# A change to a kernel

A Trainium2 kernel in Tile for eight cores. Each change is traced through the code before it is run; then its result is given, and at the end why.

## The inputs

From the reference program:

~~~python
kernel_name = 'mk_sandwich_d1_jaxref_r4_c7c149'
~~~

The reference program's inputs, by name, type and shape, before any split over the cores:

~~~text
L0_attn_x: bfloat16 [2, 4096, 256]
L0_attn_rms_w: bfloat16 [256]
L0_attn_W_in: bfloat16 [256, 1024]
L0_attn_conv_w: bfloat16 [512, 1, 4]
L0_attn_conv_b: bfloat16 [512]
L0_attn_W_x: bfloat16 [512, 544]
L0_attn_W_dt: bfloat16 [512, 512]
L0_attn_A_log: bfloat16 [512, 16]
L0_attn_W_out: bfloat16 [512, 256]
L0_ffn_router_w1: bfloat16 [256, 128]
L0_ffn_router_w2: bfloat16 [128, 16]
L0_ffn_w1: bfloat16 [16, 256, 512]
L0_ffn_w2: bfloat16 [16, 256, 512]
L0_ffn_w3: bfloat16 [16, 512, 256]
~~~

## The kernel

This version passes the check below. Parts that the changes do not touch are left out, as marked.

~~~python
import numpy as np
import concourse.bass as bass
from concourse import mybir
from concourse.kernels.custom_comms.mesh import tile_mesh_allgather_device, tile_mesh_alltoall_device
BF = mybir.dt.bfloat16
F = mybir.dt.float32
U32 = mybir.dt.uint32
AL = mybir.AluOpType
ACT = mybir.ActivationFunctionType
# ... lines 10 to 20 stand in the diff
def _tables():
    p = np.arange(128)
    e, R, s = p // 64, (p // 8) % 8, p % 8
    b = R // 4
    L = p // 32
    same = (L[:, None] == L[None, :])
    tri = same & (p[:, None] < p[None, :])
    spread = np.zeros((128, 128))
    spread[0:4, :] = (np.arange(4)[:, None] == L[None, :])
    k = np.array([[i for i in range(NP) if OF[i] <= 128 * s_ < OF[i] + NS[i]][0] for s_ in range(8)])[s]
    of, n = np.array(OF)[k], np.array(NS)[k]
    cst = np.zeros((128, 8), np.float32)
    cst[:, 0] = 8 * of + R * n + (128 * s - of)
    cst[:, 1] = b * 4096 + 4 * of + (R % 4) * n + (128 * s - of)
    cst[:, 2] = L * 64
    cst[:, 3] = L * 64 + 64
    mats = np.concatenate([np.eye(128), same, tri, spread], 1).astype(np.float32)
    r = np.arange(8)
    pc = np.zeros((8, 40), np.float32)
    pc[:, 0] = (r % 4 != 0)
    for c in range(8):
        for R_ in range(8):
            for e_ in range(2):
                for mine in range(2):
                    pc[c, 8 + (R_ * 2 + e_) * 2 + mine] = (R_, e_) < (c, mine)
    return cst, mats, pc
def kernel(tc, ins, outs):
    nc = tc.nc
    V, S, P, T = nc.vector, nc.scalar, nc.gpsimd, nc.tensor
    I = {k.replace("L0_attn_", "").replace("L0_ffn_", ""): v for k, v in ins.items()}
    out = outs[0]
    cst_np, mats_np, pc_np = _tables()
    cst_d = nc.inline_tensor(cst_np, name="cst_tab")
    mats_d = nc.inline_tensor(mats_np, name="mats_tab")
    pc_d = nc.inline_tensor(pc_np, name="pc_tab")
    pid = nc.sync.partition_id()
    bq = nc.s_assert_within(pid >> 2, 0, 1)
    base1 = nc.sync.snap(pid * 128 + bq * 3584)
    hoff = nc.s_assert_within(nc.sync.snap(pid * 128 + bq * 3584 - ((pid + 7) >> 3) * 3), 0, 8000)
    xf = I["x"][:, :, :].rearrange("b t d -> (b t) d")
    with tc.sbuf_pool(name="c", bufs=1) as C, tc.tile_pool(name="ps", bufs=1, space=bass.MemoryType.PSUM) as PS, \
         tc.tile_pool(name="dr", bufs=1, space=bass.MemoryType.DRAM) as D, \
         tc.sbuf_pool(name="sm", bufs=1) as SM:
# ... lines 64 to 86 stand in the diff
        rmsw = C.tile([128, 2], BF, name="rmsw")
        nc.sync.dma_start(rmsw[:], I["rms_w"][:].rearrange("(k p) -> p k", p=128))
        pc = C.tile([128, 40], F, name="pc")
        nc.sync.dma_start(pc[:], pc_d[bass.ds(pid, 1), :].to_broadcast([128, 40]))
        nc.sync.dma_start(cw[:], I["conv_w"][:, :, :].rearrange("(j p) o k -> p j (o k)", p=128))
        base2 = nc.sync.snap(pid * 256 + bq * 3072)
        def piece_base(k):
            return (base1 if NS[k] == 128 else base2) + 4 * OF[k]
        def load_x(k):
            o, n = OF[k] // 128, NS[k]
            nc.sync.dma_start(xa[:, o:o + n // 128], xf[bass.ds(piece_base(k), n), :].rearrange("(h p) d -> p h d", p=128))
        cb = C.tile([128, 4], BF, name="cb")
        nc.sync.dma_start(cb[:], I["conv_b"][:].rearrange("(j p) -> p j", p=128))
        load_x(1)
        for k in range(1, NP):
            nc.sync.dma_start(xh[3 * k - 3:3 * k, 1], xf[bass.ds(piece_base(k) - 3, 3), :])
        nc.sync.dma_start(wbc[:], I["W_x"][:, 512:544].rearrange("(j p) m -> p j m", p=128))
        ala = C.tile([64, 16], BF, name="ala")
        for j in range(4):
            o = nc.sync.snap(pid * 16 + j * 128)
            nc.sync.dma_start(ala[16 * j:16 * j + 16, :], I["A_log"][:, :][bass.ds(o, 16), :])
        for k in range(2, NP):
            load_x(k)
        wout = C.tile([128, 4, 256], BF, name="wout")
        rw1 = C.tile([128, 2, 128], BF, name="rw1")
        rw2 = C.tile([128, 16], BF, name="rw2")
        cst = C.tile([128, 8], F, name="cst")
        def late_loads():
            nc.sync.dma_start(wout[:], I["W_out"][:, :].rearrange("(j p) m -> p j m", p=128))
            nc.sync.dma_start(rw1[:], I["router_w1"][:, :].rearrange("(k p) m -> p k m", p=128))
            nc.sync.dma_start(rw2[:], I["router_w2"][:, :])
            nc.sync.dma_start(cst[:], cst_d[:, :])
        negh = C.tile([128, 16], F, name="negh")
        V.memset(negh[:], -0.5)
        mv = C.tile([128, 10, 2], F, name="mv")
        V.memset(mv[:], 1.0)
        rr = C.tile([128, 10], F, name="rr")
        ss = C.tile([128, 10], F, name="ss")
        nm = C.tile([128, 10], F, name="nm")
        sel = C.tile([128, 2, 8, 128], BF, name="sel")
        sel1 = C.tile([64, 8, 8], F, name="sel1")
        nA = C.tile([128, 8], F, name="nA")
        ysel = C.tile([128, 8, 2, 128], BF, name="ysel")
        nmask = C.tile([128, 16], F, name="nmask")
        V.memset(sel[:], 0.0)
        V.memset(ysel[:], 0.0)
        P.memset(sel1[:], 1.0)
        P.affine_select(sel1[:], sel1[:], pattern=[[-8, 8], [-1, 8]], compare_op=AL.is_equal, fill=0.0, base=0, channel_multiplier=1)
        P.memset(nmask[:], 1.0)
        P.affine_select(nmask[:], nmask[:], pattern=[[-8, 16]], compare_op=AL.is_ge, fill=0.0, base=0, channel_multiplier=1)
        P.affine_select(nmask[:], nmask[:], pattern=[[8, 16]], compare_op=AL.is_ge, fill=0.0, base=7, channel_multiplier=-1)
        V.tensor_copy(sel[0:64, 0].rearrange("c j (n d) -> c j n d", d=8), sel1[:].unsqueeze(2).to_broadcast([64, 8, 16, 8]))
        identb = C.tile([128, 128], BF, name="identb")
        V.tensor_copy(identb[:], ident)
        V.tensor_copy(sel[64:128, 1], sel[0:64, 0])
        def bn(dst, src, n):
            st = SM.tile([128, 6], F, name="st", tag="st", bufs=6)
            V.bn_stats(st[:n], src)
            V.bn_aggr(dst, st[:n])
        def col(i):
            return i + 1 if i else 0
        va = SM.tile([128, 10], F, name="va")
        def scales(c0, n):
            v_, m_ = va[:, c0:c0 + n], mv[:, c0:c0 + n, 1]
            r_, s_ = rr[:, c0:c0 + n], ss[:, c0:c0 + n]
            V.tensor_scalar(v_, m_, EPS, None, AL.add)
            P.tensor_tensor(r_, v_, negh[:, 0:n], AL.pow)
            yield
            V.tensor_tensor(v_, r_, r_, AL.mult)
            V.tensor_tensor(v_, v_, m_, AL.mult)
            V.tensor_scalar(v_, v_, EPS, None, AL.add)
            P.tensor_tensor(v_, v_, negh[:, 0:n], AL.pow)
            yield
            V.tensor_tensor(s_, v_, r_, AL.mult)
            V.scalar_tensor_tensor(nm[:, c0:c0 + n], mv[:, c0:c0 + n, 0], -1.0, s_, AL.mult, AL.mult)
        cwf = C.tile([128, 4, 4], F, name="cwf")
        rmsf = C.tile([128, 2], F, name="rmsf")
        rmsm = C.tile([128, 2], F, name="rmsm")
        cbf = C.tile([128, 4], F, name="cbf")
        diag = C.tile([128, 4, 4, 128], BF, name="diag")
# ... lines 167 to 181 stand in the diff
        bn(mv[:, 0, :], xa[:, 0, :], 128)
        bn(mv[0:3, 1, :], xh[0:3, 0], 3)
        g = scales(0, 2)
        next(g)
        V.tensor_copy(rmsf[:], rmsw[:])
        V.tensor_scalar(rmsm[:], rmsf[:], pc[:, 0:1], None, AL.mult)
        next(g)
        V.tensor_copy(cwf[:], cw[:])
# ... lines 190 to 209 stand in the diff
            for j in range(8):
                T.matmul(pa[:, j, :], sel[0:64, 0, j, :], ala[:], start=True, stop=True)
            am = C.tile([128, 8, 16], F, name="am")
            V.tensor_tensor(am[:], pa[:], nmask[:].unsqueeze(1).to_broadcast([128, 8, 16]), AL.mult)
            V.tensor_reduce(nA[:], am[:], AX.X, AL.add)
            pt = PS.tile([128, 8, 64], BF, name="pt", tag="mb", bufs=1)
            for j in range(8):
                T.transpose(pt[:, j, :], sel[0:64, 0, j, :], identb[0:64, 0:64])
            V.tensor_copy(ysel[:, :, 0, 0:64], pt[:])
            V.tensor_copy(ysel[:, :, 1, 64:128], pt[:])
        hlast = C.tile([128, 8, 2], BF, name="hlast")
        lg = C.tile([16, 1024], F, name="lg")
        xalld = D.tile([8192, 256], BF, name="xalld")
        outf = out[:, :, :].rearrange("b t d -> (b t) d")
        st_ = {}
        def front(k):
            n, i0 = NS[k], OF[k] // 128
            nt = n // 128
            first = k == 0
            xn = W.tile([128, nt, 256], F, name="xn", tag="xn", bufs=2)
            for h in range(nt):
                c = col(i0 + h)
                if first:
# ... lines 233 to 260 stand in the diff
                m = 0
                for xx in (xhi, xlo):
                    for kt in range(2):
                        T.matmul(dst, win[:, kt, j * 128:j * 128 + 128], xx[:, kt, lo:hi], start=(m == 0), stop=(m == 3))
                        m += 1
            def pre(j):
                pm = mm("pm")
                w_in(pm[:, 0:n + 3], j, 0, n + 3)
                return pm
            def hi_(j, pm):
                S.copy(ph_[:, j, 0:n + 3], pm[:, 0:n + 3])
            def lo_(j, pm):
                V.tensor_tensor(pl_[:, j, 0:n + 3], pm[:, 0:n + 3], ph_[:, j, 0:n + 3], AL.subtract)
            def conv(jj):
                pm = mm("cv")
                for j2 in range(2):
                    j = jj * 2 + j2
                    m = 0
                    for xx in (ph_, pl_):
                        for t in range(4):
                            T.matmul(pm[:, j2 * n:j2 * n + n], diag[:, j, t, :], xx[:, j, t:t + n], start=(m == 0), stop=(m == 7))
                            m += 1
                return pm
            def silu(jj, pm):
                for j2 in range(2):
                    j = jj * 2 + j2
                    S.activation(xs[:, j, :], pm[:, j2 * n:j2 * n + n], ACT.Silu, bias=cbf[:, j:j + 1])
            def split(jj):
                j = slice(2 * jj, 2 * jj + 2)
                (V if first else P).tensor_tensor(xsl[:, j, :], xs[:, j, :], xsh[:, j, :], AL.subtract)
            def xshc(jj):
                j = slice(2 * jj, 2 * jj + 2)
                (V.tensor_copy if first else S.copy)(xsh[:, j, :], xs[:, j, :])
            def res(jj):
                pm = mm("rs")
# ... lines 296 to 303 stand in the diff
                    j = jj * 2 + j2
                    m = 0
                    for xx in (xsh, xsl):
                        for kt in range(4):
                            T.matmul(pm[:, j2 * n:j2 * n + n], wc[:, kt, j * 128:j * 128 + 128], xx[:, kt, :], start=(m == 0), stop=(m == 7))
                            m += 1
                return pm
            def dta(jj, pm):
# ... lines 312 to 354 stand in the diff
                for kt in range(4):
# ... lines 356 to 384 stand in the diff
            n = NS[k]
            bd, bcd = st_[k]
            bb = W.tile([128, 8 * n], BF, name="bb", tag="bb", bufs=2)
            cc = W.tile([128, 8 * n], BF, name="cc", tag="cc", bufs=2)
            dts = W.tile([128, 4 * n], BF, name="dts", tag="dts", bufs=2)
            for b in range(2):
                nc.sync.dma_start(dts[64 * b:64 * b + 64, :], bd[0, :, 4 * b:4 * b + 4].rearrange("c r t -> c (r t)"))
            nc.sync.dma_start(bb[:], bcd[0:16].rearrange("n r t -> n (r t)").unsqueeze(1).to_broadcast([16, 8, 8 * n]))
            kk[k] = (bb, cc, dts)
        def load_cc(k):
            n = NS[k]
            nc.sync.dma_start(kk[k][1][:], st_[k][1][16:32].rearrange("n r t -> n (r t)").unsqueeze(1).to_broadcast([16, 8, 8 * n]))
        def load_dx(s):
            k, j = s
# ... lines 399 to 405 stand in the diff
                load_cc(k)
# ... lines 407 to 421 stand in the diff
        def scan(s, b):
# ... lines 423 to 429 stand in the diff
            k, j = s
            if k < NP - 1:
# ... lines 432 to 438 stand in the diff
            L = 4 * NS[k]
            if j == 0:
                st_["yp", k] = [PS.tile([128, 512], F, name=f"yp{b}", tag=f"yp{b}", bufs=1) for b in range(2)]
            yp = st_["yp", k]
            nq = L // 512
            for b in range(2):
                for q in range(nq):
                    T.matmul(yp[b][:], ysel[:, j, q, :], hcs[s][:, b * L + q * 512:b * L + q * 512 + 512],
                             start=(j == 0 and q == 0), stop=(j == 7 and q == nq - 1))
        def ycopy(k):
            n = NS[k]
            y64 = W.tile([64, 8, n], F, name="y64", tag="y64", bufs=1)
            w = 512 // n
            for b in range(2):
                for q in range(4 * n // 512):
                    r = 4 * b + w * q
                    S.copy(y64[:, r:r + w, :], st_["yp", k][b][64 * q:64 * q + 64, :].rearrange("p (a t) -> p a t", a=w))
            st_["y64", k] = y64
        def ysend(k):
            n = NS[k]
            yr = W.tile([128, 4, n], F, name="yr", tag="yr", bufs=1)
            tile_mesh_alltoall_device(tc, yr[:], st_["y64", k][:], "R (j a) S t -> S (R a) j t", sizes={"j": 4}, replica_groups=G8, stream="b")
            st_["y", k] = yr
        def ln_rstd(src, tag):
            m2 = SM.tile([128, 2], F, name="m2", tag="m2" + tag, bufs=4)
            bn(m2[:], src, 128)
            r2 = SM.tile([128, 1], F, name="r2", tag="r2" + tag, bufs=4)
            V.tensor_scalar(r2[:], m2[:, 1:2], EPS, None, AL.add)
            P.tensor_tensor(r2[:], r2[:], negh[:, 0:1], AL.pow)
            return m2, r2
        copies = []
        def back(k):
# ... lines 471 to 485 stand in the diff
            nb = SM.tile([128, 2], F, name="nbb", tag="nbb", bufs=2)
# ... lines 487 to 493 stand in the diff
                V.tensor_scalar(r2[:, 0:nt], m2[:, 0:nt, 1], EPS, None, AL.add)
                P.tensor_tensor(r2[:, 0:nt], r2[:, 0:nt], negh[:, 0:nt], AL.pow)
            def norm(dst, src, m2, r2, nb):
                if last:
                    for h in range(nt):
                        V.tensor_scalar(dst[:, h, :], src[:, h, :], m2[:, h, 0:1], r2[:, h:h + 1], AL.subtract, AL.mult)
                    return
                V.scalar_tensor_tensor(nb[:, 0:nt], m2[:, 0:nt, 0], -1.0, r2[:, 0:nt], AL.mult, AL.mult)
# ... lines 502 to 563 stand in the diff
                    return None
            return g
        def drain(g):
            while g is not None:
                g = step(g)
# ... lines 569 to 575 stand in the diff
            for _ in scales(2, 8):
                yield
            yield
            for _ in halo(1):
                yield
        h0 = halo(0)
        f0 = front(0)
        f0 = step(f0)
        h0 = step(h0)
        mkwc(0)
        f0 = step(f0)
        h0 = step(h0)
        V.tensor_copy(cbf[:], cb[:])
        h0 = step(h0)
        f0 = step(f0)
        f0 = step(f0)
        mkdiag(1)
        f0 = step(f0)
        mkwc(1)
        f0 = step(f0)
        mkdiag(2)
        f0 = step(f0)
        mkdiag(3)
        f0 = step(f0)
        mkwc(2)
# ... lines 601 to 650 stand in the diff
            if prev is not None:
                mul_c(prev)
                if prev[1] in HC_POOL:
                    delayed.append(prev)
# ... lines 655 to 680 stand in the diff
        W = wpool.__enter__()
        w1 = W.tile([128, 2, 2, 512], BF, name="w1")
        w2 = W.tile([128, 2, 2, 512], BF, name="w2")
        w3 = W.tile([128, 2, 4, 256], BF, name="w3")
        lgd = D.tile([8, 2, 1024], F, name="lgd")
        tile_mesh_alltoall_device(tc, lgd[:], lg[:], "R (S e) t -> S R e t", replica_groups=G8, stream="a")
        lt = W.tile([128, 128], F, name="lt")
        for e in range(2):
            (nc.sync if e else S).dma_start(lt[64 * e:64 * e + 64, :], lgd[:, e, :].rearrange("r (s f) -> r s f", s=8))
        for e in range(2):
            nc.sync.dma_start(w1[:, e], I["w1"][e].rearrange("(k p) f -> p k f", p=128))
            nc.sync.dma_start(w2[:, e], I["w2"][e].rearrange("(k p) f -> p k f", p=128))
            nc.sync.dma_start(w3[:, e], I["w3"][e].rearrange("(k p) f -> p k f", p=128))
        dat = W.tile([128, 136], F, name="dat")
        idx = W.tile([128, 64], U32, name="idx")
        io = W.tile([128, 256], F, name="io")
        P.iota(io[:], pattern=[[1, 256]], base=0, channel_multiplier=0, allow_small_or_imprecise_dtypes=True)
        iop = W.tile([128, 2], F, name="iop")
        P.iota(iop[:], pattern=[[128, 2]], base=0, channel_multiplier=1, allow_small_or_imprecise_dtypes=True)
        V.tensor_copy(dat[:, 129:131], cst[:, 0:2])
        cand = W.tile([4, 512], F, name="cand")
        lws = [lt]
        for i in range(8):
            V.max(dat[:, 8 * i:8 * i + 8], lws[i][:])
            if i == 0:
                nc.sync.dma_start(cand[:, 0:256], dat[:, 0:8])
            if i < 7:
                lw = W.tile([128, 128], F, name=f"lw{i}")
                V.match_replace(lw[:], dat[:, 8 * i:8 * i + 8], lws[i][:], -3.0e38)
                lws.append(lw)
        pv = mm("pv")
        T.transpose(pv[0:64, 0:128], dat[:, 0:64], ident)
        m8 = W.tile([64, 4, 8], F, name="m8")
        for l in range(4):
            V.max(m8[:, l, :], pv[0:64, 32 * l:32 * l + 32])
        for l in range(4):
            (S if l % 2 else nc.sync).dma_start(cand[l:l + 1, 256:320], m8[8:16, l, :])
            (S if l % 2 else nc.sync).dma_start(cand[l:l + 1, 320:512], m8[16:64, l, 0:4])
        for i in range(8):
            V.max_index(idx[:, 8 * i:8 * i + 8], dat[:, 8 * i:8 * i + 8], lws[i][:])
        V.tensor_copy(dat[:, 64:128], idx[:])
        t64 = W.tile([4, 64], F, name="t64")
        for i in range(8):
            V.max(t64[:, 8 * i:8 * i + 8], cand[:])
            if i < 7:
                V.match_replace(cand[:], t64[:, 8 * i:8 * i + 8], cand[:], -3.0e38)
        ps_ = mm("ps_")
        T.matmul(ps_[:, 0:64], spread[0:4, :], t64[:], start=True, stop=True)
        thr = W.tile([128, 1], F, name="thr")
        V.tensor_copy(thr[:], ps_[:, 63:64])
        V.tensor_scalar(dat[:, 131:132], ps_[:, 0:1], -1.0, None, AL.mult)
# ... lines 732 to 739 left out
        pc_ = mm("pc_")
        T.matmul(pc_[:, 0:1], tri, cnt[:], start=True, stop=True)
# ... lines 742 to 745 left out
        p1 = W.tile([128, 256], F, name="p1")
        t1 = W.tile([128, 256], F, name="t1")
        V.tensor_scalar(t1[:], io[:], dat[:, 128:129], None, AL.is_ge)
        V.scalar_tensor_tensor(p1[:], io[:], en[:], t1[:], AL.is_lt, AL.mult)
        pz = mm("pz")
        T.matmul(pz[:, 0:1], same, zp[:], start=True, stop=True)
        rd = W.tile([128, 1], F, name="rd")
        V.scalar_tensor_tensor(rd[:], pz[:, 0:1], 1e-9, se[:], AL.mult, AL.add)
# ... lines 754 to 759 left out
        for e in range(2):
            pg = mm("pg")
            T.matmul(pg[:, 0:133], p1[:, e * 128:e * 128 + 128], dat[:, 0:133], start=True, stop=True)
# ... lines 763 to 765 left out
            V.scalar_tensor_tensor(j1[:], io[:, 0:64], rs[:, 0:1], pg[:, 64:128], AL.is_equal, AL.mult, accum_out=rs[:, 2:3])
            V.tensor_scalar(idg[:, e:e + 1], pg[:, 129:130], rs[:, 2:3], None, AL.add)
            P.indirect_dma_start(out=xg[:, e, :], out_offset=None, in_=xalld[:],
# ... lines 769 to 771 left out
            V.scalar_tensor_tensor(j1[:], io[:, 0:64], rs[:, 0:1], pg[:, 0:64], AL.is_equal, AL.mult, accum_out=rs[:, 1:2])
# ... lines 773 to 775 left out
            V.tensor_tensor(wgt[:, e:e + 1], rs[:, 3:4], zz[:, 1:2], AL.mult)
# ... lines 777 to 779 left out
        for e in range(2):
            xl = W.tile([128, 256], F, name="xl", tag="xl", bufs=2)
            m2, r2 = ln_rstd(xg[:, e, :], "c")
            V.tensor_scalar(xl[:], xg[:, e, :], m2[:, 0:1], r2[:], AL.subtract, AL.mult)
            pt = mm("pt2")
            for kt in range(2):
                T.transpose(pt[:, kt * 128:kt * 128 + 128], xl[:, kt * 128:kt * 128 + 128], ident)
            xT = W.tile([128, 2, 128], BF, name="xT", tag="xT", bufs=2)
            V.tensor_copy(xT[:], pt[:, 0:256].rearrange("p (k t) -> p k t", k=2))
            g1 = mm("g1")
            g2 = mm("g2")
            for f in range(4):
                for kt in range(2):
                    T.matmul(g1[:, f * 128:f * 128 + 128], w1[:, e, kt, f * 128:f * 128 + 128], xT[:, kt, :], start=(kt == 0), stop=(kt == 1))
            for f in range(4):
                for kt in range(2):
                    T.matmul(g2[:, f * 128:f * 128 + 128], w2[:, e, kt, f * 128:f * 128 + 128], xT[:, kt, :], start=(kt == 0), stop=(kt == 1))
            ga = W.tile([128, 512], F, name="ga", tag="ga", bufs=2)
            S.activation(ga[:], g1[:], ACT.Silu)
            gv = W.tile([128, 4, 128], BF, name="gv", tag="gv", bufs=2)
            V.tensor_tensor(gv[:].rearrange("p f t -> p (f t)"), ga[:], g2[:], AL.mult)
            pe = mm("pe")
            for f in range(4):
                T.matmul(pe[:, 0:256], gv[:, f, :], w3[:, e, f, :], start=(f == 0), stop=(f == 3))
            V.tensor_scalar(rows[:, e, :], pe[:, 0:256], wgt[:, e:e + 1], None, AL.mult)
# ... lines 805 to 808 left out
        pi = mm("pi")
        for e in range(2):
            T.matmul(pi[:, e * 128:e * 128 + 128], idb[:, e, :], ident, start=True, stop=True)
# ... lines 812 to 819 left out
        dup = mm("dup")
        for e in range(2):
            n = 0
            for R in range(8):
                for e2 in range(2):
                    c = (R * 2 + e2) * 2 + e
                    T.matmul(dup[:, e:e + 1], mt[:, R, e2, e * 128:e * 128 + 128], pcb[:, c:c + 1], start=(n == 0), stop=(n == 15))
                    n += 1
        V.scalar_tensor_tensor(ido[:], dup[:, 0:2], 65536.0, ido[:], AL.mult, AL.add)
# ... lines 829 to 832 left out
        its = []
        for R in range(8):
            for e in range(2):
                it = W.tile([128, 1], U32, name=f"it{R}{e}")
                V.tensor_copy(it[:], ido8[:, R, e:e + 1])
                its.append(it)
        fin = [W.tile([128, 256], BF, name=f"fin{e}") for e in range(2)]
        scat = []
        for e in range(2):
            pf = mm("pf")
            n = 0
            for R in range(8):
                for e2 in range(2):
                    T.matmul(pf[:, 0:256], mt[:, R, e2, e * 128:e * 128 + 128], rows8[:, R, e2, :], start=(n == 0), stop=(n == 15))
                    n += 1
            cf = W.tile([128, 256], F, name="cf", tag="cf", bufs=2)
            S.copy(cf[:], pf[:, 0:256])
            m2, r2 = ln_rstd(cf[:], "d")
            V.tensor_scalar(cf[:], cf[:], m2[:, 0:1], r2[:], AL.subtract, AL.mult)
# ... lines 852 to 854 left out
            for R in range(8):
                sc = P.indirect_dma_start(out=outf, out_offset=bass.IndirectOffsetOnAxis(ap=its[R * 2 + e][:], axis=0), in_=fin8[:, R, :], in_offset=None,
# ... lines 857 to 861 left out
                scat.append(sc)
        wpool.__exit__(None, None, None)
~~~

## The check

Each version is built for the chip and then run in the instruction-level simulator with its race detector on. The run must end, and the outputs must be finite and agree with the reference within bounds. A version can fail by a data race, a semaphore race, a deadlock, NaN or inf, wrong values, a read of memory that it has not written, or a refusal by the build. The simulator fills memory that was never written with NaN and refuses most reads of bytes that still belong to an earlier tile. Tile gives a tile its slot at its first write; tiles of one tag take their slots in the order in which the code first writes them, while other ready work may be reordered; a deadlock over slots is found when the kernel is built.

## Change 1, to the kernel above

~~~diff
--- before.py
+++ after.py
@@ -10,11 +10,12 @@
 AX = mybir.AxisListType
 ET = mybir.EngineType
 G8 = [list(range(8))]
-NS = [128, 256, 256, 256, 128]
-OF = [0, 128, 384, 640, 896]
+NS = [128, 128, 256, 256, 128, 128]
+OF = [0, 128, 256, 512, 768, 896]
 NP = len(NS)
 EPS = 1e-5
 HC_POOL = (2, 5)
+LAG = 2.6
 def input_shard_spec():
     ax = ("core_a", "core_b", "hbm")
     return {"L0_ffn_w1": (ax, None, None), "L0_ffn_w2": (ax, None, None), "L0_ffn_w3": (ax, None, None)}
@@ -64,23 +65,23 @@
         wpool = tc.sbuf_pool(name="w", bufs=1)
         W = wpool.__enter__()
         def mm(name="mm"):
-            return PS.tile([128, 512], F, name=name, tag="mm", bufs=2)
+            return PS.tile([128, 512], F, name=name, tag="mm", bufs=3)
         def mb(name="mb"):
             return PS.tile([128, 512], F, name=name, tag="mb", bufs=1)
         order = tc.manual_schedule(engines={ET.PE, ET.Activation, ET.DVE, ET.Pool, ET.SP})
         order.__enter__()
         xa = C.tile([128, 8, 256], BF, name="xa")
-        xh = C.tile([12, 2, 256], BF, name="xh")
+        xh = C.tile([15, 2, 256], BF, name="xh")
         nc.sync.dma_start(xa[:, 0], xf[bass.ds(base1, 128), :])
         nc.sync.dma_start(xh[0:3, 0], xf[bass.ds(hoff, 3), :])
         mats = C.tile([128, 4, 128], F, name="mats")
         S.dma_start(mats[:], mats_d[:, :].rearrange("p (a m) -> p a m", a=4))
         ident, same, tri, spread = (mats[:, i, :] for i in range(4))
-        wxf = W.tile([128, 4, 512], BF, name="wxf", tag="u", bufs=3)
+        wxf = W.tile([128, 4, 512], BF, name="wxf", tag="dx", bufs=5)
         S.dma_start(wxf[:], I["W_x"][:, 0:512].rearrange("(j p) m -> p j m", p=128))
         win = C.tile([128, 2, 1024], BF, name="win")
         S.dma_start(win[:], I["W_in"][:, :].rearrange("(k p) m -> p k m", p=128))
-        wdt = W.tile([128, 4, 512], BF, name="wdt", tag="u", bufs=3)
+        wdt = W.tile([128, 4, 512], BF, name="wdt", tag="dx", bufs=5)
         S.dma_start(wdt[:], I["W_dt"][:, :].rearrange("(j p) m -> p j m", p=128))
         wbc = C.tile([128, 4, 32], BF, name="wbc")
         cw = C.tile([128, 4, 4], BF, name="cw")
@@ -167,15 +168,15 @@
         def mkdiag(j):
             for t in range(4):
                 V.tensor_scalar(diag[:, j, t, :], identb[:], cwf[:, j, t:t + 1], None, AL.mult)
-        wxt = W.tile([128, 4, 512], BF, name="wxt", tag="u", bufs=3)
+        wxt = W.tile([128, 4, 512], BF, name="wxt", tag="dx", bufs=5)
         for kt in range(4):
-            pt = PS.tile([128, 512], BF, name="ptx", tag="dp", bufs=3)
+            pt = PS.tile([128, 512], BF, name="ptx", tag="dp", bufs=2)
             for j in range(4):
                 T.transpose(pt[:, j * 128:j * 128 + 128], wxf[:, j, kt * 128:kt * 128 + 128], identb[:])
             S.copy(wxt[:, kt, :], pt[:])
         wc = C.tile([128, 4, 512], BF, name="wc")
         def mkwc(j):
-            pt = PS.tile([128, 512], F, name="pwc", tag="dp", bufs=3)
+            pt = PS.tile([128, 512], F, name="pwc", tag="dp", bufs=2)
             for kt in range(4):
                 T.matmul(pt[:], wxt[:, kt, j * 128:j * 128 + 128], wdt[:, kt, :], start=(kt == 0), stop=(kt == 3))
             S.copy(wc[:, j, :], pt[:])
@@ -190,20 +191,20 @@
         mkdiag(0)
         for _ in g:
             pass
-        hal = C.tile([128, 2, 15], F, name="hal")
+        hal = C.tile([128, 2, 18], F, name="hal")
         def halo(w):
-            n, p0 = (3, 0) if w == 0 else (12, 3)
+            n, p0 = (3, 0) if w == 0 else (15, 3)
             c = 1 if w == 0 else 9
-            xnh = C.tile([12, 256], F, name=f"xnh{w}")
+            xnh = C.tile([15, 256], F, name=f"xnh{w}")
             V.tensor_scalar(xnh[:n], xh[0:n, w], mv[0:n, c, 0:1], ss[0:n, c:c + 1], AL.subtract, AL.mult)
             yield
             ph = mb("ph")
             for kt in range(2):
-                T.transpose(ph[:, kt * 12:kt * 12 + n], xnh[:n, kt * 128:kt * 128 + 128], ident[0:n, 0:n])
+                T.transpose(ph[:, kt * 16:kt * 16 + n], xnh[:n, kt * 128:kt * 128 + 128], ident[0:n, 0:n])
             yield
             rm = rmsm if w == 0 else rmsf
             for kt in range(2):
-                V.tensor_scalar(hal[:, kt, p0:p0 + n], ph[:, kt * 12:kt * 12 + n], rm[:, kt:kt + 1], None, AL.mult)
+                V.tensor_scalar(hal[:, kt, p0:p0 + n], ph[:, kt * 16:kt * 16 + n], rm[:, kt:kt + 1], None, AL.mult)
             yield
         def late_consts():
             pa = PS.tile([128, 8, 16], F, name="pa", tag="mb", bufs=1)
@@ -233,28 +234,28 @@
                     V.tensor_scalar(xn[:, h, :], xa[:, i0 + h, :], mv[:, c, 0:1], ss[:, c:c + 1], AL.subtract, AL.mult)
                 else:
                     S.activation(xn[:, h, :], xa[:, i0 + h, :], ACT.Identity, bias=nm[:, c:c + 1], scale=ss[:, c:c + 1])
-            yield
+            yield LAG
             xnT = mm("xnT")[:, 0:2 * n].rearrange("p (k t) -> p k t", k=2)
             for h in range(nt):
                 for kt in range(2):
                     T.transpose(xnT[:, kt, h * 128:h * 128 + 128], xn[:, h, kt * 128:kt * 128 + 128], ident)
-            yield
+            yield LAG
             xhi = W.tile([128, 2, n + 4], BF, name="xhi", tag="xhi", bufs=2)
             xlo = W.tile([128, 2, n + 4], BF, name="xlo", tag="xlo", bufs=2)
             for kt in range(2):
                 S.activation(xhi[:, kt, 3:n + 3], xnT[:, kt, :], ACT.Copy, scale=rmsf[:, kt:kt + 1])
             V.tensor_copy(xhi[:, :, 0:3], hal[:, :, 3 * k:3 * k + 3])
             V.tensor_tensor(xlo[:, :, 0:3], hal[:, :, 3 * k:3 * k + 3], xhi[:, :, 0:3], AL.subtract)
-            yield
+            yield LAG
             for kt in range(2):
                 V.scalar_tensor_tensor(xlo[:, kt, 3:n + 3], xnT[:, kt, :], rmsf[:, kt:kt + 1], xhi[:, kt, 3:n + 3], AL.mult, AL.subtract)
-            yield
+            yield LAG
             ph_ = W.tile([128, 4, n + 4], BF, name="xph", tag="xph", bufs=1)
             pl_ = W.tile([128, 4, n + 4], BF, name="xpl", tag="xpl", bufs=1)
             xs = W.tile([128, 4, n], F, name="xs", tag="xs", bufs=1)
             xsh = W.tile([128, 4, n], BF, name="xsh", tag="xsh", bufs=1)
             xsl = W.tile([128, 4, n], BF, name="xsl", tag="xsl", bufs=1)
-            sres = W.tile([128, 4, n], F, name="sres", tag="sres", bufs=3)
+            sres = W.tile([128, 4, n], F, name="sres", tag="sres", bufs=4)
             st_["sres", k] = sres
             both = W.tile([128, 2, 4, n], BF, name="both", tag="both", bufs=2)
             def w_in(dst, j, lo, hi):
@@ -296,8 +297,8 @@
                 for j2 in range(2):
                     w_in(pm[:, j2 * n:j2 * n + n], 4 + jj * 2 + j2, 3, n + 3)
                 return pm
-            def res_act(jj, pm):
-                S.activation(sres[:, jj * 2:jj * 2 + 2, :], pm[:, 0:2 * n].rearrange("p (a t) -> p a t", a=2), ACT.Silu)
+            def res_cp(jj, pm):
+                S.copy(sres[:, jj * 2:jj * 2 + 2, :], pm[:, 0:2 * n].rearrange("p (a t) -> p a t", a=2))
             def dtm(jj):
                 pm = mm("dt")
                 for j2 in range(2):
@@ -312,43 +313,38 @@
                 S.activation(both[:, 0, jj * 2:jj * 2 + 2, :], pm[:, 0:2 * n].rearrange("p (a t) -> p a t", a=2), ACT.Softplus)
             def dtx(jj):
                 V.tensor_tensor(both[:, 1, jj * 2:jj * 2 + 2, :], both[:, 0, jj * 2:jj * 2 + 2, :], xsh[:, jj * 2:jj * 2 + 2, :], AL.mult)
-            p0 = pre(0)
-            p1 = pre(1)
-            yield
-            hi_(0, p0)
-            hi_(1, p1)
-            yield
-            lo_(0, p0)
-            p2 = pre(2)
-            lo_(1, p1)
-            yield
+            pp = [pre(j) for j in range(3)]
+            yield LAG
+            for j in range(3):
+                hi_(j, pp[j])
+            yield LAG
+            for j in range(3):
+                lo_(j, pp[j])
+            yield LAG
+            p3 = pre(3)
+            r0 = None if first else res(0)
             c0 = conv(0)
-            hi_(2, p2)
-            yield
-            lo_(2, p2)
+            yield LAG
+            hi_(3, p3)
+            if not first:
+                res_cp(0, r0)
+            yield LAG
+            lo_(3, p3)
+            yield LAG
+            c1 = conv(1)
+            r1 = None if first else res(1)
+            yield LAG
             silu(0, c0)
-            p3 = pre(3)
-            yield
-            hi_(3, p3)
-            xshc(0)
-            yield
-            lo_(3, p3)
-            split(0)
-            yield
-            c1 = conv(1)
-            r0 = None if first else res(0)
-            yield
             silu(1, c1)
             if not first:
-                res_act(0, r0)
-                r1 = res(1)
-            yield
+                res_cp(1, r1)
+                S.activation(sres[:], sres[:], ACT.Silu)
+            xshc(0)
             xshc(1)
-            if not first:
-                res_act(1, r1)
-            yield
+            yield LAG
+            split(0)
             split(1)
-            yield
+            yield LAG
             pm = mm("bcp")
             m = 0
             for xx in (xsh, xsl):
@@ -356,29 +352,28 @@
                     T.matmul(pm[0:32, 0:n], wbc[:, kt, :], xx[:, kt, :], start=(m == 0), stop=(m == 7))
                     m += 1
             d0 = dtm(0)
-            yield
+            d1 = dtm(1)
+            yield LAG
             bc = W.tile([32, n], BF, name="bc", tag="bc", bufs=2)
             S.copy(bc[:], pm[0:32, 0:n])
             dta(0, d0)
-            d1 = dtm(1)
-            yield
+            dta(1, d1)
             bcd = D.tile([32, 8, n], BF, name=f"bcd{k}")
             tile_mesh_allgather_device(tc, bcd[:], bc[:], "R n t -> S n R t", replica_groups=G8, stream="a")
-            dta(1, d1)
+            yield LAG
             dtx(0)
-            yield
             dtx(1)
-            yield
+            yield LAG
             bd = D.tile([2, 64, 8, n], BF, name=f"bd{k}")
             tile_mesh_alltoall_device(tc, bd[:], both[:], "R (S a) q j t -> S q (j a) R t", replica_groups=G8, stream="a")
             st_[k] = (bd, bcd)
-            yield
+            yield LAG
             if first:
-                for jj in range(2):
-                    r0 = res(jj)
-                    yield
-                    res_act(jj, r0)
-                    yield
+                r0, r1 = res(0), res(1)
+                yield LAG
+                for jj, r in enumerate((r0, r1)):
+                    S.activation(sres[:, jj * 2:jj * 2 + 2, :], r[:, 0:2 * n].rearrange("p (a t) -> p a t", a=2), ACT.Silu)
+                yield LAG
         SL = [(k, j) for k in range(NP) for j in range(8)]
         dxs, us, aa, hhs, hcs, kk = {}, {}, {}, {}, {}, {}
         def loads(k):
@@ -399,7 +394,7 @@
             n = NS[k]
             if j == 0:
                 loads(k)
-            dx = W.tile([128, 8 * n], BF, name="dx", tag="dx", bufs=3)
+            dx = W.tile([128, 8 * n], BF, name="dx", tag="dx", bufs=5)
             nc.sync.dma_start(dx[:], st_[k][0][1, 8 * j:8 * j + 8].rearrange("d r t -> d (r t)").unsqueeze(0).to_broadcast([16, 8, 8 * n]))
             dxs[s] = dx
             if j == 0:
@@ -407,15 +402,15 @@
         def mul_u(s):
             k, j = s
             n = NS[k]
-            u = W.tile([128, 8 * n], BF, name="u", tag="u", bufs=3)
-            (V if s == (0, 0) else P).tensor_tensor(u[:], dxs[s][:], kk[k][0][:], AL.mult)
+            u = dxs[s]
+            (V if s == (0, 0) else P).tensor_tensor(u[:], u[:], kk[k][0][:], AL.mult)
             us[s] = u
         def decay(s, b):
             k, j = s
             L = 4 * NS[k]
-            a = W.tile([128, L], F, name="a", tag="a", bufs=4)
+            a = W.tile([128, L], F, name="a", tag="a", bufs=6)
             for q in range(L // 512):
-                dp = PS.tile([128, 512], F, name="dp", tag="dp", bufs=3)
+                dp = PS.tile([128, 512], F, name="dp", tag="dp", bufs=2)
                 T.matmul(dp[:], sel[:, b, j, :], kk[k][2][:, q * 512:q * 512 + 512], start=True, stop=True)
                 S.activation(a[:, q * 512:q * 512 + 512], dp[:], ACT.Exp, scale=nA[:, j:j + 1])
             aa[s, b] = a
@@ -423,7 +418,7 @@
             k, j = s
             L = 4 * NS[k]
             if b == 0:
-                hhs[s] = W.tile([128, 2 * L], BF, name="hh", tag="hh", bufs=3)
+                hhs[s] = W.tile([128, 2 * L], BF, name="hh", tag="hh", bufs=4)
             V.tensor_tensor_scan(hhs[s][:, b * L:b * L + L], aa[s, b][:], us[s][:, b * L:b * L + L],
                                  0.0 if k == 0 else hlast[:, j, b:b + 1], AL.mult, AL.add)
         def keep(s):
@@ -432,7 +427,7 @@
                 V.tensor_copy(hlast[:, j, :], hhs[s][:].rearrange("p (b t) -> p b t", b=2)[:, :, 4 * NS[k] - 1])
         def mul_c(s):
             k, j = s
-            hcs[s] = W.tile([128, 8 * NS[k]], BF, name="hc", tag="hc", bufs=3)
+            hcs[s] = hhs[s]
             (P if j in HC_POOL else V).tensor_tensor(hcs[s][:], hhs[s][:], kk[k][1][:], AL.mult)
         def outp(s):
             k, j = s
@@ -471,15 +466,21 @@
             n, i0 = NS[k], OF[k] // 128
             nt = n // 128
             last = k == NP - 1
+            ycopy(k)
+            yield LAG
+            ysend(k)
+            yield 7.0
+            while k and ("done", k - 1) not in st_:
+                yield 0.5
             yr = st_["y", k]
             yg = W.tile([128, 4, n], BF, name="yg", tag="yg", bufs=1)
             (V if last else P).tensor_tensor(yg[:], yr[:], st_["sres", k][:], AL.mult)
-            yield
+            yield LAG
             po = mb("po")
             for h in range(nt):
                 for kt in range(4):
                     T.matmul(po[:, h * 256:h * 256 + 256], yg[:, kt, h * 128:h * 128 + 128], wout[:, kt, :], start=(kt == 0), stop=(kt == 3))
-            yield
+            yield LAG
             o = W.tile([128, nt, 256], F, name="o", tag="o", bufs=1)
             m2 = SM.tile([128, 2, 2], F, name="m2b", tag="m2b", bufs=2)
             r2 = SM.tile([128, 2], F, name="r2b", tag="r2b", bufs=2)
@@ -487,7 +488,7 @@
             for h in range(nt):
                 c = col(i0 + h)
                 V.scalar_tensor_tensor(o[:, h, :], xa[:, i0 + h, :], rr[:, c:c + 1], po[:, h * 256:h * 256 + 256], AL.mult, AL.add)
-            yield
+            yield LAG
             def stats(src, m2, r2):
                 for h in range(nt):
                     bn(m2[:, h, :], src[:, h, :], 128)
@@ -502,62 +503,62 @@
                 for h in range(nt):
                     S.activation(dst[:, h, :], src[:, h, :], ACT.Identity, bias=nb[:, h:h + 1], scale=r2[:, h:h + 1])
             stats(o, m2, r2)
-            yield
-            yield
+            yield 2 * LAG
             x1 = W.tile([128, nt, 256], F, name="x1", tag="x1", bufs=1)
             norm(x1, o, m2, r2, nb)
-            yield
+            yield LAG
             V.tensor_tensor(x1[:], x1[:], xa[:, i0:i0 + nt, :], AL.add)
-            yield
+            yield LAG
             xb = W.tile([128, nt, 256], BF, name="xb", tag="xb", bufs=2)
             S.copy(xb[:], x1[:])
             m3 = SM.tile([128, 2, 2], F, name="m3b", tag="m3b", bufs=2)
             r3 = SM.tile([128, 2], F, name="r3b", tag="r3b", bufs=2)
             nb3 = SM.tile([128, 2], F, name="nb3", tag="nb3", bufs=2)
             stats(x1, m3, r3)
-            yield
+            yield 2 * LAG
             xr = xalld[8 * OF[k]:8 * OF[k] + 8 * n, :].rearrange("(r t) d -> r t d", r=8)
             tile_mesh_allgather_device(tc, xr, xb[:], "R p h d -> S R (h p) d", replica_groups=G8, stream="c")
-            yield
+            yield LAG
             x2 = W.tile([128, nt, 256], F, name="x2", tag="o", bufs=1)
             norm(x2, x1, m3, r3, nb3)
-            yield
+            yield LAG
             x1T = mb("x1T")[:, 0:2 * n].rearrange("p (k t) -> p k t", k=2)
             for h in range(nt):
                 for kt in range(2):
                     T.transpose(x1T[:, kt, h * 128:h * 128 + 128], x2[:, h, kt * 128:kt * 128 + 128], ident)
-            yield
+            yield LAG
             x1h = W.tile([128, 2, n], BF, name="x1h", tag="x1h", bufs=1)
             x1l = W.tile([128, 2, n], BF, name="x1l", tag="x1l", bufs=1)
             S.copy(x1h[:], x1T)
-            yield
+            yield LAG
             V.tensor_tensor(x1l[:], x1T, x1h[:], AL.subtract)
-            yield
+            yield LAG
             pm = mb("pr")
             m = 0
             for xx in (x1h, x1l):
                 for kt in range(2):
                     T.matmul(pm[:, 0:n], rw1[:, kt, :], xx[:, kt, :], start=(m == 0), stop=(m == 3))
                     m += 1
-            yield
+            yield LAG
             hd = W.tile([128, n], F, name="hd", tag="hd", bufs=1)
             S.activation(hd[:], pm[:, 0:n], ACT.Silu)
             hdh = W.tile([128, n], BF, name="hdh", tag="hdh", bufs=1)
             hdl = W.tile([128, n], BF, name="hdl", tag="hdl", bufs=1)
             S.copy(hdh[:], hd[:])
-            yield
+            yield LAG
             V.tensor_tensor(hdl[:], hd[:], hdh[:], AL.subtract)
-            yield
+            yield LAG
             pm = mb("pl")
             T.matmul(pm[0:16, 0:n], rw2[:], hdh[:], start=True, stop=False)
             T.matmul(pm[0:16, 0:n], rw2[:], hdl[:], start=False, stop=True)
-            yield
+            yield LAG
             S.copy(lg[:, OF[k]:OF[k] + n], pm[0:16, 0:n])
             for b in range(2):
                 r0 = 8 * OF[k] + 4 * b * n
                 cp = nc.sync.dma_start(out[b, 4 * OF[k]:4 * OF[k] + 4 * n, :], xalld[r0:r0 + 4 * n, :])
                 copies.append(cp)
-            yield
+            st_["done", k] = True
+            yield LAG
         def step(g, m=1):
             for _ in range(m):
                 if g is not None and next(g, "end") == "end":
@@ -569,7 +570,7 @@
         def stats_rest():
             for i in (1, 2):
                 bn(mv[:, col(i), :], xa[:, i, :], 128)
-            bn(mv[0:12, 9, :], xh[:, 1], 12)
+            bn(mv[0:15, 9, :], xh[:, 1], 15)
             yield
             for i in range(3, 8):
                 bn(mv[:, col(i), :], xa[:, i, :], 128)
@@ -601,50 +602,67 @@
         f0 = step(f0)
         f0 = step(f0)
         f0 = step(f0)
-        f0 = step(f0)
         mkwc(3)
         sr = stats_rest()
         while 0 not in st_:
             f0 = step(f0)
             if f0 is not None:
                 sr = step(sr)
+        drain(sr)
         late_consts()
         S.activation(nA[:], nA[:], ACT.Exp)
         V.tensor_scalar(nA[:], nA[:], -1.0, None, AL.mult)
-        drain(sr)
+        drain(f0)
+        def fronts():
+            for k in range(1, NP):
+                while clock[1] < k - 2:
+                    yield 0.5
+                yield from front(k)
+        clock = [0.0, -1]
+        jobs = []
+        def run(d):
+            clock[0] += d
+            for q in list(jobs):
+                while q[1] <= clock[0]:
+                    lag = next(q[0], None)
+                    if lag is None:
+                        jobs.remove(q)
+                        break
+                    q[1] = max(clock[0], q[1]) + lag if lag != 0.5 else clock[0] + 0.5
+        fq = [fronts(), 0.0]
+        jobs.append(fq)
+        run(0.0)
+        for _ in range(3):
+            run(LAG)
         load_dx(SL[0])
         load_dx(SL[1])
+        for _ in range(4):
+            run(LAG)
         load_dx(SL[2])
-        drain(f0)
-        fr, bk = front(1), None
-        fr = step(fr, 8)
+        load_dx(SL[3])
         mul_u(SL[0])
         mul_u(SL[1])
-        decay(SL[0], 0)
-        decay(SL[0], 1)
+        for s in SL[0:2]:
+            decay(s, 0)
+            decay(s, 1)
         late_loads()
         prev, delayed = None, []
         for g, s in enumerate(SL):
             k, j = s
-            nxt = SL[g + 1] if g + 1 < len(SL) else None
-            def chores(nf, nb):
-                nonlocal fr, bk
-                fr = step(fr, nf)
-                bk = step(bk, nb)
-            if j == 2 and k > 0:
-                bk = back(k - 1)
-            if g + 3 < len(SL):
-                if SL[g + 3][1] == 0:
-                    drain(fr)
-                    fr = None
-                load_dx(SL[g + 3])
-            if g + 2 < len(SL):
-                mul_u(SL[g + 2])
+            clock[1] = k
+            nx2 = SL[g + 2] if g + 2 < len(SL) else None
+            d = 1.5 * NS[k] / 256
+            if g + 4 < len(SL):
+                while SL[g + 4][0] not in st_:
+                    run(0.5)
+                load_dx(SL[g + 4])
+            if nx2:
+                mul_u(nx2)
             scan(s, 0)
-            if nxt:
-                decay(nxt, 0)
-            chores(1, 1)
-            ready = [t for t in delayed]
+            if nx2:
+                decay(nx2, 0)
+            run(d)
+            ready = list(delayed)
             delayed = []
             for t in ready:
                 outp(t)
@@ -655,26 +673,20 @@
                 else:
                     outp(prev)
                 if prev[1] == 7:
-                    ycopy(prev[0])
-            chores(1, 1)
+                    jobs.append([back(prev[0]), clock[0]])
+            run(d)
             scan(s, 1)
-            if nxt:
-                decay(nxt, 1)
-            chores(1, 1)
+            if nx2:
+                decay(nx2, 1)
+            run(d)
             keep(s)
-            chores(1, 1)
-            if j == 0 and k > 0:
-                ysend(k - 1)
+            run(d)
             prev = s
-            if j == 7:
-                drain(bk)
-                bk = None
-                fr = front(k + 2) if k + 2 < NP else None
         mul_c(prev)
         outp(prev)
-        ycopy(NP - 1)
-        ysend(NP - 1)
-        drain(back(NP - 1))
+        jobs.append([back(NP - 1), clock[0]])
+        while jobs:
+            run(0.5)
         order.__exit__(None, None, None)
         wpool.__exit__(None, None, None)
         wpool = tc.sbuf_pool(name="w2", bufs=1, reuse_waits="tile")
~~~

### Trace

1. Hunks in order.
- Constants: six pieces, `NS = [128, 128, 256, 256, 128, 128]`, new `OF`, `LAG = 2.6`.
- PSUM: `mm` 2→3, `dp` 3→2. `xh` and `xnh` grow to 15 rows, `hal` to 18 columns, and the halo offset becomes `kt * 16`.
- SBUF: `wxf`, `wdt`, `wxt` move from tag `u` to tag `dx` (5). `sres` goes to 4, `a` to 6, `hh` to 4. Tags `u` and `hc` vanish; their products are now in place.
- `front` is regrouped and uses `res_cp` plus an in-place Silu.
- `back` now contains `ycopy`, `ysend`, a 7.0 lag and a gate on `("done", k-1)`.
- A trace-time clock, `jobs` and `run`, replaces `chores`. Prefetch is four `dx` ahead, decay two ahead.

2. Indices. Does every 128-row block fall in a piece? The pieces cover 0, 128, 256-511, 512-767, 768, 896, so `_tables` finds one for each. `xh` rows `3*k-3:3*k` for k=1..5 fill 0..14, and the statistics read `xh[:, 1]` over 15 rows. `hal[:, :, 3*k:3*k+3]` ends at 18. In `ph`, 16+15 columns stay inside one bank. This closes.

3. PSUM count: mm 3 + mb 1 + dp 2 + yp0 + yp1 = 8 banks, which is the limit. SBUF per partition: minus 3·4096 (`u`), minus 3·4096 (`hc`), plus 2·4096 (`dx`), 2·4096 (`a`), 4096 (`hh`) and 4096 (`sres`) nets to zero. `hal` adds 24 bytes, so growth is negligible.

4. Does `front` hold more than three `mm` tiles? `pp` takes three, and `lo_` frees them before `p3, r0, c0`. `res_cp(0)` and `lo_(3)` free two before `c1, r1`. `silu` and `res_cp(1)` free all before `bcp, d0, d1`. The peak is exactly three.

5. `dx` at iteration g: live tiles are g, g+1, g+2, g+3 and the newly loaded g+4, five in all. The tile g-1 had its last read in `scan(prev, 1)`. The early weights end at `mkwc(3)`, before `load_dx(SL[0])`. For `a`, the initial four drop by one at each scan before each decay. For `hh`, g, g-1 and a delayed g-2 make three of four.

6. Does the in-place `hcs[s] = hhs[s]` spoil the carried state? `keep(s)` is issued in iteration g, while `mul_c(prev)` overwrites the tile in g+1, so `hlast` takes the unscaled value. `u[:] = u * bb` is elementwise on one identical pattern, so nothing is read after being overwritten.

7. Front 0: before the loop, steps 8 to 10 emit `p3, c0`, `hi_(3)` and `lo_(3)`, then `mkwc(3)`. `dtm` comes only inside `while 0 not in st_`, so `wc` is whole. `mkdiag(2)` and `mkdiag(3)` precede `conv(1)`. `drain(sr)` precedes front 1, so its `hal` and `ss` are written.

8. Question: `yr` has tag `yr`, `bufs=1`. Is each `ysend(k+1)` emitted after the only reader of the old tile, `tensor_tensor(yg[:], yr[:], ...)` in `back(k)`? That reader now waits for `("done", k - 1)`, but `ysend` stands before that gate. The clock must be run by hand.

9. Fronts. `st_[k]` is set on step 16 of `front(k)`, counting from 0. Seven `run(LAG)` calls bring the clock to 18.2 with step 7 done. On the 0.75, 0.5 and 1.5 grids a 2.6 lag becomes 3.0. So `st_[1]` appears at 45.2, and the stall at g=4 ends there; piece 1 starts at 57.2. `front(2)` starts at 48.2 and sets `st_[2]` at 96.2; piece 2 starts at 108.2. `st_[3]` is at 147.2, piece 3 at 171.2. `st_[4]` is at 198.2, piece 4 at 222.2. `st_[5]` is at 249.2, piece 5 at 261.2, and the loop ends at 285.2.

10. Backs. After the `yg` step there are fourteen single and two double lags before `st_["done", k]`, about 53 units.
- back(0): `ysend` 61.7, `yg` 69.2, done 123.2.
- back(1): `ysend` 114.2, `yg` 123.2, done 177.2.
- back(2): `ysend` 177.2, `yg` 184.7, done 238.7.
- back(3): `ysend` 226.7, `yg` 238.7. Its stages then fall at 241.7, 244.7, 247.7, 252.95, 255.95, 258.95, 264.2, 267.2, 270.2, 273.2, 276.2, 279.2, 282.2, 285.2 and 288.2, with done at 291.2.
- back(4): `ysend` 265.7, after `yg(3)`. From 273.2 it polls until 291.2.
- back(5): appended at 285.2 after the loop; `ycopy` at 285.7, `ysend(5)` at 288.7.

11. So `ysend(5)` is emitted at 288.7 and `yg(4)` at 291.2. For k=0..3 the order was right (`yg(3)` 238.7 before `ysend(4)` 265.7); only the last pair is reversed. The all-to-all into `yr(5)` needs the single slot, which is released only after `P.tensor_tensor(yg[:], yr[:], ...)` of piece 4. That instruction stands later in the order held by `manual_schedule` for PE, Activation, DVE, Pool and SP.

12. Does this close into a cycle? It does if the all-to-all, or its ready signal, is issued on Pool: Pool would hold at the collective while the release waits behind it on the same queue. `last` is false for k=4, so `yg(4)` is on Pool. The Trainium skill (the GPSIMD engine reference) says GPSIMD can issue the instruction that triggers a collective. The helper's body is not printed, so its engine is not shown. From SP the wait would resolve, since `yg(4)` needs only `yr(4)`, `sres(4)` and the `yg` slot freed by `po(3)`.

13. Other single slots. `y64(5)` at 285.7 follows `ysend(4)` at 265.7. Each `yp` is copied by the job run right after `outp` of j=7, before the next j=0 write. `sres(5)`, near 225, reuses `sres(1)`, read at 123.2. The `mb` tiles of `back` stay behind the done gate, so only one back uses them at a time. `bb`, `cc` and `dts` for piece k are loaded at (k-1, 4), after the last `mul_c` of k-2.

14. Weighing: arithmetic, PSUM and SBUF counts and the in-place products hold. The one reversed pair is `yr(5)` before the read of `yr(4)` with one buffer. A slot deadlock found by the build is the likeliest failure, and it is met before any value exists. The doubt is the unseen issuing engine of the all-to-all; if it is not Pool, the version should pass.

Verdict before the run: it deadlocks (chance of passing: 35 in 100).

### Result

The version deadlocked.

~~~text
concourse.bass_interp.DeadlockException: Deadlock detected!
Tile yr_2817 (needed by I-2819, InstRemoteDMABroadcastHostgenTriggerAnt from custom_comms/mesh.py::135) is waiting for a slot of tag 'yr' (without tag= or offset=, a tile's tag is its name) of pool 'w' (bufs=1); all of that tag's slots are held by yr_2696.
If the tiles on a line above must be live at the same time, raise bufs= for their tag or give some of them another tag.
Core 0, ins I-2820, InstRegisterAlu from custom_comms/mesh.py::135 deadlocked waiting for instruction I-2819, InstRemoteDMABroadcastHostgenTriggerAnt from custom_comms/mesh.py::135 to start in instruction I-2820
Core 0, ins I-2822, InstRemoteDMABroadcastHostgenTriggerAnt from custom_comms/mesh.py::144 deadlocked waiting for instruction I-2819, InstRemoteDMABroadcastHostgenTriggerAnt from custom_comms/mesh.py::135 to complete in instruction I-2822
Core 0, ins I-2822, InstRemoteDMABroadcastHostgenTriggerAnt from custom_comms/mesh.py::144 deadlocked waiting for instruction I-2820, InstRegisterAlu from custom_comms/mesh.py::135 to start in instruction I-2822
Core 0, ins I-2823, InstRemoteWaitInc from custom_comms/mesh.py::156 deadlocked waiting for instruction I-2822, InstRemoteDMABroadcastHostgenTriggerAnt from custom_comms/mesh.py::144 to complete in instruction I-2823
Core 0, ins I-2823, InstRemoteWaitInc from custom_comms/mesh.py::156 deadlocked waiting for instruction I-2819, InstRemoteDMABroadcastHostgenTriggerAnt from custom_comms/mesh.py::135 to start in instruction I-2823
Core 0, ins I-2828, InstTensorTensor from kernel.py::477 deadlocked waiting for instruction I-2823, InstRemoteWaitInc from custom_comms/mesh.py::156 to start in instruction I-2828
Core 0, ins I-2830, InstMatmult from kernel.py::482 deadlocked waiting for instruction I-2828, InstTensorTensor from kernel.py::477 to complete in instruction I-2830
[cut]
~~~

## Trying a fix

Step 11 found it: `yr_2817` is the tile of `ysend(5)`, `yr_2696` that of piece 4. I-2819 holds the send order for a slot that the later `yg(4)` frees. A gate on the emission of `yg` restores the order without the space of a second buffer.

~~~diff
--- before.py
+++ after.py
@@ -469,4 +469,6 @@
             ycopy(k)
             yield LAG
+            while k and ("yg", k - 1) not in st_:
+                yield 0.5
             ysend(k)
             yield 7.0
@@ -476,4 +478,5 @@
             yg = W.tile([128, 4, n], BF, name="yg", tag="yg", bufs=1)
             (V if last else P).tensor_tensor(yg[:], yr[:], st_["sres", k][:], AL.mult)
+            st_["yg", k] = True
             yield LAG
             po = mb("po")
~~~

By the clock of steps 9 and 10 only `ysend(5)` moves, from 288.7 to 291.2, where `back(4)` stands earlier in `jobs` and emits `yg(4)` first. The gate cannot spin, since `yg(4)` does not depend on piece 5. Tile counts and space stay as they are. The remaining risk is a race or wrong value that the deadlock hid, in the printed regrouping or in a left-out helper. Chance of passing: 77 in 100.

The patched version passed the check.

The run confirms that the order of `ysend` and `yg` was the fault and that no second one hid behind it; the patched version was not run on a chip. The patch cures it. It gives up having piece 5's exchange ahead of `yg(4)`, which one slot could not serve anyway. Two buffers for `yr` would also do, if the extra tile fits; no run tested that.

## Why change 1 failed

Tiles of one tag take slots in code order, and `manual_schedule` keeps each engine's order, so with one buffer the reader of the old tile must be emitted before the next writer whenever the writer's wait would hold that reader's engine, or an engine whose later work the reader needs. The rule comes from the code and the message. Before the change, `drain(bk)` at `j == 7` emitted all of `back(k - 1)` before `ysend(k)`. The build stops while ordering, so no program reaches a chip.

The trace in hindsight. Steps 8 to 11 decided it: the hand-run clock put `ysend(5)` at 288.7 and `yg(4)` at 291.2, and a recount gives the same numbers.

Step 7 is false in "`hi_(3)` and `lo_(3)`, then `mkwc(3)`": eleven front-0 calls precede `mkwc(3)`, and the eleventh emits `conv(1)`. Nothing follows from it, since `wc` is first read later, in `dtm`, and the diagonals are already made.

Step 12 left the issuing engine of the unprinted all-to-all open. The message settles it: the product, issued with `P`, waits for the collective's instructions to start, so they share Pool's order. The alternative of an SP issue falls away.

To carry over. When a generator gains a gate or a lag between the write of a `bufs=1` tile and its only reader, run the emission clock by hand through the last piece, where the tail can let the next writer be emitted first. Check whether the reader, or anything that it needs, stands later on the same engine as the waiting writer.
